# A change to a kernel

A Trainium2 kernel in raw Bass. Each change is traced through the code before it is run; then its result is given, and at the end why.

## The inputs

From the reference program:

~~~python
kernel_name = 'mk_gnn_resnorm_d2_gnn_r8_8383c6'
~~~

The reference program's inputs, by name, type and shape:

~~~text
x: float32 [6250, 256]
src: int32 [100000]
dst: int32 [100000]
edge_weight: float32 [100000]
L0_gnn_centers: float32 [64]
L0_gnn_widths: float32 [64]
L0_gnn_rbf_w1: float32 [64, 64]
L0_gnn_rbf_b1: float32 [64]
L0_gnn_rbf_w2: float32 [64, 64]
L0_gnn_rbf_b2: float32 [64]
L0_gnn_filt_w1: float32 [64, 256]
L0_gnn_filt_b1: float32 [256]
L0_gnn_filt_w2: float32 [256, 256]
L0_gnn_filt_b2: float32 [256]
L0_gnn_filt_w3: float32 [256, 256]
L0_gnn_filt_b3: float32 [256]
L0_gnn_node_w: float32 [256, 256]
L0_gnn_node_b: float32 [256]
L0_gnn_ln_g: float32 [256]
L0_gnn_ln_b: float32 [256]
L0_gnn_gate_w: float32 [256, 256]
L0_gnn_gate_b: float32 [256]
~~~

## The kernel

This version passes the check below. Parts that the changes do not touch are left out, as marked.

~~~python
import math
from contextlib import ExitStack
import concourse.bass as bass
import concourse.mybir as mybir
P = 128
N = 6250
H = 256
HALF = H // 2
R = 64
NB = -(-N // P)
NP = NB * P
E = 100000
GT = 4
SU = 6
EC = -(-E // (P * SU)) * SU
CA = EC * 11 // 30 // (2 * SU) * 2 * SU
COLS = (CA, EC - CA, EC)
# ... lines 18 to 21 left out
TILES = (ST[0] + ST[1], ST[2])
# ... lines 23 to 25 left out
GB = UNITS[1] - 2
GR = 3
NB2 = NB + NB % 2
assert UNITS[0] % 2 == 0 and GA % 2 == 0 and GB % 2 == 1 and GB + 1 < GA and GA + UNITS[2] < G0
assert G0 % 2 == 1 and G1 % 2 == 1 and GR + NB < GA and NB % 2 == 1
PAD_NODE = NP - 1
CB = 7
CHUNKS = NB // CB
ACW = HALF + 1
GW = GT * P // 2
# ... lines 36 to 44 stand in the diff
    f32, bf16, i32 = mybir.dt.float32, mybir.dt.bfloat16, mybir.dt.int32
    ALU, ACT = mybir.AluOpType, mybir.ActivationFunctionType
    y_rows = nc.dram_tensor("y_rows", (NP, H), f32).ap()
    x1_half = [nc.dram_tensor(f"x1_half{k}", (NP, HALF), f32).ap() for k in range(2)]
    records = [nc.dram_tensor(f"records{s}", (P * ST[s], 4), f32).ap() for s in range(3)]
    slot_rows = nc.dram_tensor("slot_rows", (2, TILES[0] * P), f32).ap()
    with ExitStack() as ctx:
        def sb(name, shape, dt=f32):
            return ctx.enter_context(nc.sbuf_tensor(name, shape, dt))
        def sem(name):
            return ctx.enter_context(nc.semaphore(name))
        lane = sb("lane", [P, P])
        ident = sb("ident", [P, P])
        before = sb("before", [P, P])
# ... lines 59 to 67 left out
        gws = sb("gws", [P, 2, H])
        gb = sb("gb", [P, 2, H])
# ... lines 70 to 77 left out
        agg = sb("agg", [P, NB * H])
# ... lines 79 to 89 left out
        A1 = 17 * EC
        arena1 = sb("arena1", [P, A1])
        at = 0
        def take(n):
            nonlocal at
            at += n
            return arena1[:, at - n:at]
        stage_rec = [take(4 * EC) for _ in range(2)]
        stage_adr = [take(EC).bitcast(i32) for _ in range(2)]
        key_i = [take(EC).bitcast(i32) for _ in range(2)]
# ... lines 100 to 106 stand in the diff
            nonlocal at2
            n = math.prod(shape)
            v = arena2[:, at2:at2 + n]
            at2 += n
            if len(shape) == 2:
                v = v.rearrange("p (a b) -> p a b", a=shape[0])
            if len(shape) == 3:
                v = v.rearrange("p (a b c) -> p a b c", a=shape[0], b=shape[1])
            return v
        gath = [ring(GT, H) for _ in range(2)]
        de = [ring(2, GW) for _ in range(2)]
        sq = ring(GW)
        th = [ring(GW) for _ in range(2)]
        up1 = ring(GW)
        rcp = ring(GW)
        rbf = [ring(GW) for _ in range(2)]
        s1 = [ring(GW) for _ in range(2)]
# ... lines 124 to 130 stand in the diff
        tile_no = arena2[:, 2 * CB * H:2 * CB * H + TILES[0]]
        reached = arena2[0:NB, 2 * CB * H + TILES[0]:2 * CB * H + 2 * TILES[0]]
        at2 = 2 * CB * H + 2 * TILES[0]
        eq1, run1, rank1 = ring(COLS[1]), ring(COLS[1]), ring(COLS[1])
        assert at2 <= 33 * GW
        RB = -(-max(ST[0], ST[1]) // P)
        rows_of_slots = sb("rows_of_slots", [P, 2, RB, P])
        msg2 = [(s2, s3)[k].rearrange("p a b -> p (a b)")[:, 0:GT * ACW].rearrange("p (t f) -> p t f", t=GT)
                for k in range(2)]
        hot = [sb(f"hot{k}", [P, GT, P]) for k in range(2)]
        idx = [sb(f"idx{k}", [P, GT], i32) for k in range(2)]
        sc_rec = [sb(f"sc_rec{k}", [P, SU, 4]) for k in range(2)]
# ... lines 143 to 148 stand in the diff
        rdeg = [sb(f"rdeg{k}", [P, NB]) for k in range(2)]
        ps = ctx.enter_context(nc.psum_tensor("ps", [P, 8, 512], f32))
        edges_in, weights_in = sem("edges_in"), sem("weights_in")
        default_set, default_out = sem("default_set"), sem("default_out")
        consts = sem("consts")
        carrier = sem("carrier")
        fused_mm, params_set, biases_set = sem("fused_mm"), sem("params_set"), sem("biases_set")
        counted, prefix_mm, tiles_set = sem("counted"), sem("prefix_mm"), sem("tiles_set")
        starts_mm, reached_set, table_mm, table_set = (
            sem("starts_mm"), sem("reached_set"), sem("table_mm"), sem("table_set"))
        envelope = sem("envelope")
        chain = sem("chain")
        sorted_key = sem("sorted_key")
        xt_in, y_mm, y_evac, y_out = sem("xt_in"), sem("y_mm"), sem("y_evac"), sem("y_out")
        sc_staged = sem("sc_staged")
        scattered = [[sem(f"scattered{k}{b}") for b in range(2)] for k in range(3)]
        rec_in = [sem(f"rec_in{s}") for s in range(3)]
        rank_chain = sem("rank_chain")
        rows_mm, rows_evac, rows_out = sem("rows_mm"), sem("rows_evac"), sem("rows_out")
        de_in = [sem(f"de_in{b}") for b in range(2)]
        squared, tanh_done, rbf_done = sem("squared"), sem("tanh_done"), sem("rbf_done")
        rbf_chain = sem("rbf_chain")
        l1_mm, l23_mm, l4_mm, l5_mm = sem("l1_mm"), sem("l23_mm"), sem("l4_mm"), sem("l5_mm")
        s1_done, s2_done, s3_done = sem("s1_done"), sem("s2_done"), sem("s3_done")
# ... lines 173 to 179 stand in the diff
        scaled = [sem(f"scaled{k}") for k in range(2)]
        agg2_mm = [sem(f"agg2_mm{k}") for k in range(2)]
        added2 = [sem(f"added2{k}") for k in range(2)]
        fv, fact, out_done = sem("fv"), sem("fact"), sem("out_done")
        block = ctx.enter_context(nc.Block())
        y_v = y_rows.rearrange("(c j p) n -> c p j n", p=P, j=CB)
        x_v = x.rearrange("(c j p) n -> c p j n", p=P, j=CB)
        out_v = out.rearrange("(c j p) n -> c p j n", p=P, j=CB)
        x1_v = [t.rearrange("(c j p) n -> c p j n", p=P, j=CB) for t in x1_half]
        xT_v = xT.rearrange("(k p) (c n) -> c p k n", p=P, c=CHUNKS)
        rec_v = [t.rearrange("(p t) f -> p t f", p=P) for t in records]
        def hold(eng, s, value):
            eng.wait_ge(s, value)
            eng.sem_inc(carrier)
        def pairs(eng, body, lo, hi):
# ... lines 195 to 200 stand in the diff
                body(c)
        def single(body, *groups):
            for g in groups:
                body(g, g // 2, g % 2)
        def all_groups(eng, body, n):
            single(body, 0, 1, 2)
            pairs(eng, body, 3, n - 3)
            single(body, n - 2, n - 1)
        def slot_uses(n, b):
            return (n + 1 - b) // 2
# ... lines 211 to 221 left out
        def _(sp):
            for t, d in ((key_i[0], src), (key_i[1], dst), (wt, wgt)):
                sp.dma_start(t, d).then_inc(edges_in, 16)
            for t, d in ((w2t, w2T), (f1s, f1), (col, cols), (r3, rows)):
                sp.dma_start(t[:, :], d).then_inc(weights_in, 16)
            for t, d in ((f2s, f2), (f3s, f3), (nws, node_w), (gws, gate_w)):
                sp.dma_start(t[:, :, :], d.rearrange("(k p) n -> p k n", p=P)).then_inc(weights_in, 16)
            for k in range(2):
                sp.dma_start(gb[:, k, :], ln_gb[k:k + 1, :].to_broadcast([P, H])).then_inc(weights_in, 16)
            sp.wait_ge(default_set, 5)
            for h in range(2):
                sp.dma_start(w1d[h * R:(h + 1) * R, h * R:(h + 1) * R], w1).then_inc(weights_in, 16)
            for s in range(3):
                sp.dma_start(rec_v[s], rec[0][:, 0:ST[s], :]).then_inc(default_out, 16)
            def y_step(c):
                sp.dma_start(xt_c, xT_v[c]).then_inc(xt_in, 16)
                sp.wait_ge(y_evac, 4 * c + 4)
                sp.dma_start(y_v[c], y_c).then_inc(y_out, 16)
            with sp.Fori(0, CHUNKS) as c:
                y_step(c)
            sp.wait_ge(y_out, 16 * CHUNKS)
            def load_part(s):
                for b in range(2):
                    sp.wait_ge(scattered[s][b], 16 * SU * slot_uses(UNITS[s], b))
                sp.dma_start(rec[0][:, TILE0[s]:TILE0[s] + ST[s], :], rec_v[s]).then_inc(rec_in[s], 16)
                sp.wait_ge(rows_evac, 4 * s + 4)
                full = ST[s] // P
                for f in range(2):
                    o = slot_rows[f, TILE0[s] * P:(TILE0[s] + ST[s]) * P]
                    sp.dma_start(o[0:full * P * P].rearrange("(j t l) -> t j l", t=P, l=P),
                                 rows_of_slots[:, f, 0:full, :]).then_inc(rows_out, 16)
                    sp.dma_start(o[full * P * P:ST[s] * P].rearrange("(t l) -> t l", l=P),
                                 rows_of_slots[0:ST[s] - full * P, f, full, :]).then_inc(rows_out, 16)
                sp.wait_ge(rows_out, 64 * s + 64)
            load_part(0)
            def load_de(g, q, b):
                if not (isinstance(g, int) and g < 2):
                    sp.wait_ge(rbf_done, g - 1)
                for f in range(2):
                    for h in range(2):
                        sp.dma_start(de[b][h * R:(h + 1) * R, f, :],
                                     slot_rows[f:f + 1, bass.ds(g * (GT * P) + h * GW, GW)].to_broadcast([R, GW])
                                     ).then_inc(de_in[b], 16)
            single(load_de, 0, 1, 2)
            pairs(sp, load_de, 3, GA - 2)
            single(load_de, GA - 1)
            load_part(1)
            single(load_de, GA)
            pairs(sp, load_de, GA + 1, G0 - 1)
# ... lines 271 to 282 stand in the diff
            sp.wait_ge(out_done, 16 * CHUNKS)
        @block.gpsimd
        def _(pool):
            nc.gpsimd.iota(lane[:, :], [[1, P]], base=0, channel_multiplier=0,
                           allow_small_or_imprecise_dtypes=True).then_inc(consts, 1)
            nc.gpsimd.iota(tile_no, [[1, TILES[0]]], base=0, channel_multiplier=0,
                           allow_small_or_imprecise_dtypes=True).then_inc(consts, 1)
            nc.gpsimd.memset(ones[:, :], 1.0).then_inc(consts, 1)
            nc.gpsimd.memset(ones3[:, :], 1.0).then_inc(consts, 1)
# ... lines 292 to 294 left out
            nc.gpsimd.affine_select(out=ident[:, :], in_=ones[:, :], compare_op=ALU.is_equal, fill=0.0,
                                    base=0, pattern=[[1, P]], channel_multiplier=-1).then_inc(consts, 1)
            nc.gpsimd.memset(agg[:, :], 0.0).then_inc(consts, 1)
            def scatter(s):
                def body(u, q, b):
                    hold(pool, sc_staged, 2 * u + 2 + 2 * sum(UNITS[:s]))
                    for t in range(SU):
                        pool.indirect_dma_start(
                            records[s], bass.IndirectOffsetOnAxis(ap=sc_adr[b][:, t:t + 1], axis=0),
                            sc_rec[b][:, t, :], None).then_inc(scattered[s][b], 16)
                return body
            def gather(g, q, b):
                hold(pool, idx_staged, g + 1)
                if not (isinstance(g, int) and g < 2):
                    hold(pool, msg_done, 2 * g - 2)
                for t in range(GT):
                    pool.indirect_dma_start(
                        gath[b][:, t, :], None, y_rows,
                        bass.IndirectOffsetOnAxis(ap=idx[b][:, t:t + 1], axis=0)).then_inc(gathered[b], 16)
            pool.wait_ge(default_out, 48)
            single(scatter(0), 0, 1, 2)
            pairs(pool, scatter(0), 3, UNITS[0] - 2)
            single(scatter(0), UNITS[0] - 1)
            single(scatter(1), 0, 1)
# ... lines 319 to 321 left out
            def gather_scatter_dst(g, q, b):
                gather(g, q, b)
                scatter(2)(g - GA, q - GA // 2, b)
            pool.wait_ge(y_out, 16 * CHUNKS)
            single(gather_scatter_src, 0, 1, 2)
            pairs(pool, gather_scatter_src, 3, GB - 1)
            single(gather, *range(GB, GA))
            single(gather_scatter_dst, GA, GA + 1, GA + 2)
            pairs(pool, gather_scatter_dst, GA + 3, GA + UNITS[2] - 1)
# ... lines 331 to 336 stand in the diff
                    hold(pool, idx2_staged[k], g + 1)
                    if not (isinstance(g, int) and g < 2):
                        hold(pool, scaled[k], g - 1)
                    for t in range(GT):
                        pool.indirect_dma_start(
                            gath[b][:, t, 0:HALF], None, x1_half[k],
                            bass.IndirectOffsetOnAxis(ap=idx[b][:, t:t + 1], axis=0)).then_inc(gathered2[k][b], 16)
                if k:
                    hold(pool, scaled[0], G0)
                all_groups(pool, gather2, GROUPS[k])
        @block.scalar
        def _(act):
            act.wait_ge(envelope, 1)
            nc.scalar.activation(run, eq, ACT.Sin).then_inc(envelope, 1)
            def y_evacuate(c):
                if not isinstance(c, int):
                    act.wait_ge(y_out, 16 * c)
                for j in range(4):
                    w = 2 if j < 3 else 1
                    act.wait_ge(y_mm, 4 * c + j + 1)
                    nc.scalar.activation(y_c[:, 2 * j:2 * j + w, :].rearrange("p a b -> p (a b)"),
                                         ps[:, j, 0:w * H], ACT.Copy).then_inc(y_evac, 1)
            chunks(act, y_evacuate)
            def stage(s):
                def body(u, q, b):
                    if not isinstance(u, int) or u >= 2:
                        hold(act, scattered[s][b], 16 * SU * q)
                    elif s:
                        hold(act, scattered[s - 1][b], 16 * SU * slot_uses(UNITS[s - 1], b))
                    nc.scalar.activation(sc_rec[b][:, :, :].rearrange("p a b -> p (a b)"),
                                         stage_rec[s // 2][:, bass.ds(u * (4 * SU) + 4 * COL0[s], 4 * SU)],
                                         ACT.Copy).then_inc(sc_staged, 1)
                    nc.scalar.activation(sc_adr[b][:, :], stage_adr[s // 2][:, bass.ds(u * SU + COL0[s], SU)],
                                         ACT.Copy).then_inc(sc_staged, 1)
                return body
            act.wait_ge(sorted_key, 1)
            single(stage(0), 0, 1, 2)
            pairs(act, stage(0), 3, UNITS[0] - 2)
            single(stage(0), UNITS[0] - 1)
            act.wait_ge(sorted_key, 2)
            single(stage(1), 0, 1)
            def evacuate_rows(s):
# ... lines 379 to 382 left out
                for f, j, w, bank, c in row_blocks(s):
                    if j == full - 1:
                        nc.scalar.activation(rows_of_slots[:, f, 0:full, :].rearrange("p a b -> p (a b)"),
                                             ps[:, bank, 0:full * P], ACT.Copy).then_inc(rows_evac, 1)
                    if j == full:
                        nc.scalar.activation(rows_of_slots[0:w, f, j, :], ps[0:w, bank, c:c + P],
                                             ACT.Copy).then_inc(rows_evac, 1)
            act.wait_ge(table_set, 3)
            evacuate_rows(0)
            def radial(g, q, b):
# ... lines 393 to 397 left out
                nc.scalar.activation(th[b], sq, ACT.Tanh, scale=zscale[:, 0:1]).then_inc(tanh_done, 1)
# ... lines 399 to 408 left out
            def silu3(g):
                for m in range(2):
                    act.wait_ge(l4_mm, 2 * g + m + 1)
                    nc.scalar.activation(s3[:, m, :], ps[:, 3 + m, :], ACT.Silu,
                                         bias=col[:, 5 + m:6 + m]).then_inc(s3_done, 1)
            def stage_idx(g, q, b):
                if not (isinstance(g, int) and g < 2):
                    hold(act, gathered[b], 16 * GT * q)
                nc.scalar.activation(idx[b][:, :], rec[0][:, bass.ds(g * GT, GT), 1],
                                     ACT.Copy).then_inc(idx_staged, 1)
# ... lines 419 to 440 left out
            single(act_group(1), 0, 1, 2)
            pairs(act, act_group(1), 3, GB - 1)
            single(act_group(0), GB)
            evacuate_rows(1)
            act.wait_ge(rec_in[1], 16)
            single(act_group(0), *range(GB + 1, GA))
            act.wait_ge(sorted_key, 3)
            single(act_group(2), GA, GA + 1, GA + 2)
            pairs(act, act_group(2), GA + 3, GA + UNITS[2] - 1)
            single(act_group(0), GA + UNITS[2], GA + UNITS[2] + 1)
# ... lines 451 to 474 stand in the diff
                    if not isinstance(g, int) or g >= 2:
                        hold(act, gathered2[k][b], 16 * GT * q)
                    elif k:
                        hold(act, gathered2[0][b], 16 * GT * slot_uses(G0, b))
                    nc.scalar.activation(idx[b][:, :], rec[k][:, bass.ds(g * GT, GT), 1],
                                         ACT.Copy).then_inc(idx2_staged[k], 1)
                all_groups(act, stage_idx2, GROUPS[k])
            with act.Fori(0, CHUNKS) as c:
                act.wait_ge(fv, FV * c + FV_VAR)
                nc.scalar.activation(std[:, :], var_eps[:, :], ACT.Sqrt).then_inc(fact, 1)
        @block.tensor
        def _(pe):
            mm = nc.tensor.matmul
            pe.wait_ge(weights_in, 16 * n_weights)
            pe.wait_ge(consts, 6)
            mm(ps[:, 4, 0:H], w2t[:, :], f1s[:, :], start=True, stop=True)
            for m in range(2):
                last = mm(ps[:, 5, m:m + 1], f1s[:, m * P:(m + 1) * P], col[0:R, 7:8], start=True, stop=True)
            last.then_inc(fused_mm, 1)
            pe.wait_ge(biases_set, 1)
            def y_product(c):
                pe.wait_ge(xt_in, 16 * c + 16)
                for j in range(CB):
                    if j % 2 == 0 and not isinstance(c, int):
                        pe.wait_ge(y_evac, 4 * c + j // 2 - 3)
                    o = ps[:, j // 2, (j % 2) * H:(j % 2 + 1) * H]
                    for k in range(2):
                        mm(o, xt_c[:, k, j * P:(j + 1) * P], nws[:, k, :], start=(k == 0), stop=False)
                    last = mm(o, ones3[:, :], bias3[:, 1, :], start=False, stop=True)
                    if j % 2 or j == CB - 1:
                        last.then_inc(y_mm, 1)
            def prefix(s):
                pe.wait_ge(counted, s + 1)
                mm(ps[:, 6, 0:NB], before[:, :], cnt[:, 0:NB], start=True, stop=True)
                mm(ps[:, 6, 64:64 + NB], ones[:, :], cnt[:, 0:NB], start=True, stop=True)
                mm(ps[0:NB, 6, 128:129], cnt[:, 0:NB], ones[:, 0:1], start=True, stop=True).then_inc(prefix_mm, 1)
                pe.wait_ge(tiles_set, s + 1)
                mm(ps[0:NB, 6, 130:131], before[0:NB, 0:NB], ntc[:, :], start=True, stop=True).then_inc(starts_mm, 1)
                pe.wait_ge(reached_set, s + 1)
                for bank, lo, hi in table_parts(s):
                    last = mm(ps[:, bank, 0:hi - lo], ones[0:NB, :], reached[:, lo:hi], start=True, stop=True)
                last.then_inc(table_mm, 1)
# ... lines 517 to 525 left out
            def part_rows(s):
                pe.wait_ge(rec_in[s], 16)
                for f, j, w, bank, c in row_blocks(s):
                    at = TILE0[s] + j * P
                    last = nc.tensor.transpose(ps[0:w, bank, c:c + P], rec[0][:, at:at + w, 2 + f], ident[:, :])
                last.then_inc(rows_mm, 1)
                pe.wait_ge(rows_evac, 4 * s + 4)
            part_rows(0)
            def layer1(g, q, b):
# ... lines 535 to 537 left out
                mm(ps[:, 0, 0:GW], w1d[:, :], rbf[b], start=True, stop=True).then_inc(l1_mm, 1)
            def layer23(g, q, b):
                pe.wait_ge(s1_done, g + 1)
                for m in range(2):
                    for h in range(2):
                        last = mm(ps[:, 1 + h, m * GW:(m + 1) * GW],
                                  w23[h * R:(h + 1) * R, m * P:(m + 1) * P],
                                  s1[b][h * R:(h + 1) * R, :], start=True, stop=True)
                last.then_inc(l23_mm, 1)
            def layer4(g):
                pe.wait_ge(s2_done, 2 * g + 2)
                for m in range(2):
                    for k in range(2):
                        last = mm(ps[:, 3 + m, :], f2s[:, k, m * P:(m + 1) * P], s2[:, k, :],
                                  start=(k == 0), stop=(k == 1))
                    last.then_inc(l4_mm, 1)
            def layer5(g):
                pe.wait_ge(s3_done, 2 * g + 2)
                for t in range(GT):
                    if t % 2 == 0 and not (isinstance(g, int) and g < 1):
                        pe.wait_ge(msg_done, 2 * g + t // 2 - 1)
                    o = ps[:, 5 + t // 2, (t % 2) * H:(t % 2 + 1) * H]
                    for k in range(2):
                        mm(o, s3[:, k, t * P:(t + 1) * P], f3s[:, k, :], start=(k == 0), stop=False)
                    last = mm(o, ones3[:, :], bias3[:, 0, :], start=False, stop=True)
                    if t % 2:
                        last.then_inc(l5_mm, 1)
            def aggregate(g, b):
                pe.wait_ge(hot_done, g + 1)
                for h in range(2):
                    pe.wait_ge(msg_done, 2 * g + h + 1)
                    if not (isinstance(g, int) and g == 0):
                        pe.wait_ge(added, 4 * g - 2 + 2 * h)
                    if h:
                        pe.wait_ge(s1_done, min(g + 3, G0) if isinstance(g, int) else g + 3)
                    for t in (2 * h, 2 * h + 1):
                        last = mm(ps[:, 7 * (1 - h), (t % 2) * H:(t % 2 + 1) * H], hot[b][:, t, :], msg[:, t, :],
                                  start=True, stop=True)
                    last.then_inc(agg_mm, 1)
# ... lines 577 to 586 left out
            pe_group(0, 0, 0, before_it=False)
            single(pe_group, 1, 2)
            pairs(pe, pe_group, 3, GB - 1)
            single(pe_group, GB)
            pe.wait_ge(msg_done, 2 * GB)
            pe.wait_ge(added, GT * GB)
            part_rows(1)
            single(pe_group, GB + 1)
            pairs(pe, pe_group, GB + 2, G0 - 3)
            single(pe_group, G0 - 2)
# ... lines 597 to 619 stand in the diff
                    pe.wait_ge(scaled[k], g + 1)
                    if not (isinstance(g, int) and g < 2):
                        pe.wait_ge(added2[k], GT * (g - 1))
                    for t in range(GT):
                        last = mm(ps[:, 2 * b + t // 2, (t % 2) * H:(t % 2) * H + ACW], hot[b][:, t, :],
                                  msg2[b][:, t, :], start=True, stop=True)
                        if t % 2:
                            last.then_inc(agg2_mm[k], 1)
                if k:
                    pe.wait_ge(added2[0], GT * G0)
                all_groups(pe, aggregate2, GROUPS[k])
        @block.vector
        def _(dve):
            V = nc.vector
            def stepper(s, start=0):
                n = [0]
                def step(ins):
                    n[0] += 1
                    ins.then_inc(s, 1)
                    dve.wait_ge(s, start + n[0])
                step.count = n
                return step
# ... lines 642 to 645 left out
            step = stepper(chain)
            dve.wait_ge(edges_in, 48)
            step(V.tensor_scalar(run, wt, 0.5 / CUTOFF, None, ALU.mult))
            step(V.scalar_tensor_tensor(eq, run, -1.0, run, ALU.mult, ALU.max))
            step(V.tensor_scalar(run, eq, ROUND, None, ALU.add))
            step(V.tensor_scalar(run, run, -ROUND, None, ALU.add))
            step(V.tensor_tensor(eq, eq, run, ALU.subtract))
            step(V.scalar_tensor_tensor(run, eq, -1.0, eq, ALU.mult, ALU.max))
            V.tensor_scalar(eq, run, -2.0 * math.pi, 0.5 * math.pi, ALU.mult, ALU.add).then_inc(envelope, 1)
# ... lines 655 to 657 left out
            step(V.scalar_tensor_tensor(srec[0][:, :, 3], run, 1.0, blk, ALU.add, ALU.mult))
# ... lines 659 to 668 left out
            def count(s):
                done = step.count[0]
                with dve.Fori(0, NB2 // 2) as i:
                    for j, scratch in enumerate((eq, run)):
                        dve.wait_ge(chain, done + 2 * i + (j - 1))
                        V.tensor_scalar(columns(s, scratch), columns(s, blk), lane[:, bass.ds(2 * i + j, 1)],
                                        None, ALU.is_equal, ALU.add,
                                        accum_out=cnt[:, bass.ds(2 * i + j, 1)]).then_inc(chain, 1)
                step.count[0] += NB2
                dve.wait_ge(chain, step.count[0])
# ... lines 679 to 694 left out
                for row, width in (((0, H), (1, ACW)) if s < 2 else ((2, ACW),)):
                    p = TROW[row]
                    for bank, lo, hi in table_parts(s):
                        last = V.tensor_scalar(table[p:p + 1, TILE0[s] + lo:TILE0[s] + hi],
                                               ps[p:p + 1, bank, 0:hi - lo], -1.0, float(width),
                                               ALU.add, ALU.mult)
                last.then_inc(table_set, 1)
                dve.wait_ge(table_set, s + 1)
            def ranks(s):
# ... lines 704 to 706 left out
                done = step.count[0]
                with dve.Fori(0, NB2 // 2) as i:
                    def after(n):
                        dve.wait_ge(chain, done + 8 * i + n)
# ... lines 711 to 714 left out
                    for j, (e, r, _) in enumerate(sets):
                        after(j + 1)
                        V.tensor_tensor_scan(r, e, e, offs[:, bass.ds(2 * i + j, 1)],
                                             ALU.add, ALU.max).then_inc(chain, 1)
                    for j, (e, r, _) in enumerate(sets):
                        after(j + 3)
                        V.tensor_tensor(r, r, e, ALU.mult).then_inc(chain, 1)
                    for j, (e, r, a) in enumerate(sets):
                        after(j + 5)
                        V.tensor_tensor(a, a, r, ALU.add).then_inc(chain, 1)
                step.count[0] += 4 * NB2
                dve.wait_ge(chain, step.count[0])
            def addresses(step, s, second_rank):
# ... lines 728 to 734 left out
                V.scalar_tensor_tensor(columns(s, stage_adr[s // 2]), lane_i, float(ST[s]), tile_i,
                                       ALU.mult, ALU.add).then_inc(sorted_key, 1)
# ... lines 737 to 744 left out
            V.tensor_scalar(zscale[:, :], zscale[:, :], 0.25, None, ALU.mult).then_inc(params_set, 1)
            dve.wait_ge(fused_mm, 1)
            V.tensor_copy(w23[:, :], ps[:, 4, 0:H])
            V.tensor_tensor(b23[:, :], ps[:, 5, 0:2], col[:, 3:5], ALU.add).then_inc(params_set, 1)
# ... lines 749 to 754 left out
            for k in (1, 2):
                o = r3b[1][:, :] if k == 1 else bias3[:, :, :].rearrange("p a b -> p (a b)")
                i = r3b[0][:, :] if k == 1 else r3b[1][:, :]
                last = V.scalar_tensor_tensor(o, part[k][:, :], ident[0:3, k:k + 1], i, ALU.mult, ALU.add)
                if k == 1:
                    step(last)
            last.then_inc(biases_set, 1)
# ... lines 762 to 771 left out
            def radial_basis(g, q, b):
                dve.wait_ge(tanh_done, g + 1)
                V.tensor_scalar(up1, th[b], 1.0, None, ALU.add).then_inc(rbf_chain, 1)
# ... lines 775 to 777 left out
                V.reciprocal(rcp, up1).then_inc(rbf_chain, 1)
# ... lines 779 to 781 left out
                V.scalar_tensor_tensor(rbf[b], rcp, -0.5, de[b][:, 1, :], ALU.add, ALU.mult).then_inc(rbf_done, 1)
# ... lines 783 to 786 left out
            def messages(g, q, b):
                dve.wait_ge(gathered[b], 16 * GT * q + 16 * GT)
                for h in range(2):
                    dve.wait_ge(l5_mm, 2 * g + h + 1)
                    V.tensor_tensor(msg[:, 2 * h:2 * h + 2, :].rearrange("p a b -> p (a b)"), ps[:, 5 + h, :],
                                    gath[b][:, 2 * h:2 * h + 2, :].rearrange("p a b -> p (a b)"),
                                    ALU.mult).then_inc(msg_done, 1)
# ... lines 794 to 799 left out
            def add_up(g):
                places = places_of(0, H, g)
                for t in range(GT):
                    if not (isinstance(g, int) and g == 0 and t == 0):
                        dve.wait_ge(added, GT * g + t)
                    dve.wait_ge(agg_mm, 2 * g + t // 2 + 1)
                    rows_of = agg[:, bass.ds(places[t], H)]
                    V.tensor_tensor(rows_of, rows_of, ps[:, 7 * (1 - t // 2), (t % 2) * H:(t % 2 + 1) * H],
                                    ALU.add).then_inc(added, 1)
            def rank_turn(g, n):
                at = g - GR
                dve.wait_ge(rank_chain, 4 * at + n + 1)
                ins = (V.tensor_scalar(eq, blk, lane[:, bass.ds(at, 1)], None, ALU.is_equal) if n == 0 else
                       V.tensor_tensor_scan(run, eq, eq, offs[:, bass.ds(at, 1)], ALU.add, ALU.max) if n == 1 else
                       V.tensor_tensor(run, run, eq, ALU.mult) if n == 2 else
                       V.tensor_tensor(rank, rank, run, ALU.add))
# ... lines 816 to 834 left out
            radial_basis(1, 0, 1)
            single(dve_group(before_it=False), 0)
            single(dve_group(), 1, 2)
            pairs(dve, dve_group(ranking=True), GR, GR + NB - 2)
            single(dve_group(ranking=True), GR + NB - 1)
            dve.wait_ge(rank_chain, 4 * NB + 1)
            addresses(stepper(rank_chain, 4 * NB + 1), 2, None)
            single(dve_group(), GR + NB)
            pairs(dve, dve_group(), GR + NB + 1, G0 - 3)
# ... lines 844 to 856 stand in the diff
                dve.sem_inc(carrier)
# ... lines 858 to 895 stand in the diff
                def scale(g, q, b):
                    dve.wait_ge(gathered2[k][b], 16 * GT * q + 16 * GT)
                    V.tensor_tensor(msg2[b][:, :, 0:HALF], gath[b][:, :, 0:HALF],
                                    rec[k][:, bass.ds(g * GT, GT), 2:3].to_broadcast([P, GT, HALF]),
                                    ALU.mult).then_inc(scaled[k], 1)
                def sums(g, b):
                    places = places_of(1 + k, ACW, g)
                    for t in range(GT):
                        if not (isinstance(g, int) and g == 0 and t == 0):
                            dve.wait_ge(added2[k], GT * g + t)
                        dve.wait_ge(agg2_mm[k], 2 * g + t // 2 + 1)
                        rows_of = acc[k][:, bass.ds(places[t], ACW)]
                        V.tensor_tensor(rows_of, rows_of,
                                        ps[:, 2 * b + t // 2, (t % 2) * H:(t % 2) * H + ACW],
                                        ALU.add).then_inc(added2[k], 1)
                def group2(g, q, b):
                    one_hot(k, g, b, hot2_done[k])
                    scale(g, q, b)
                    if not (isinstance(g, int) and g == 0):
# ... lines 915 to 917 left out
            step = stepper(chain, step.count[0])
            step.count[0] = 0
            for k in range(2):
                deg = acc[k].rearrange("p (n f) -> p n f", f=ACW)[:, :, HALF]
                step(V.tensor_scalar(rdeg[k][:, :], deg, 1.0, None, ALU.max))
                step(V.reciprocal(rdeg[k][:, :], rdeg[k][:, :]))
            def last_chunk(c):
                step = stepper(fv, FV * c)
                for k in range(2):
                    sums_of = acc[k][:, bass.ds(c * (CB * ACW), CB * ACW)].rearrange("p (j f) -> p j f", f=ACW)
                    last = V.tensor_tensor(by_block(last_c[1])[:, :, k * HALF:(k + 1) * HALF], sums_of[:, :, 0:HALF],
                                           rdeg[k][:, bass.ds(c * CB, CB), None].to_broadcast([P, CB, HALF]),
                                           ALU.mult)
                step(last)
                step(V.tensor_tensor(last_c[0], last_c[1], agg[:, bass.ds(c * (CB * H), CB * H)], ALU.add))
                moments(step, last_c[0])
                assert step.count[0] == FV_VAR
                dve.wait_ge(fact, c + 1)
                if not isinstance(c, int):
                    dve.wait_ge(out_done, 16 * c)
                normalise(step, last_c[2], last_c[0])
# ... lines 939 to 973 left out
~~~

## The check

Each version is built for the chip and then run in the instruction-level simulator with its race detector on. The run must end, and the outputs must be finite and agree with the reference within bounds. A version can fail by a data race, a semaphore race, a deadlock, NaN or inf, wrong values, a read of memory that it has not written, or a refusal by the build. The simulator fills memory that was never written with NaN and refuses most reads of bytes that still belong to an earlier tile. The race detector takes semaphore waits and drains, with what follows from them, as order. Queue order serves between TensorE's matmuls and transposes, except in the row-tile case below; on another engine it does not order a compute instruction's write after an earlier compute instruction's read, whatever the distance. It also counts as data races, when nothing orders them, two engines on one PSUM bank and 32-partition quadrant, reads included; two matmuls from different row tiles of one tiling mode into one bank and quadrant; and two Pool instructions in which different Q7 cores both read or both write the same 16 partitions, the cores being counted from each operand's start partition. A wait on an engine's compute instruction covers its earlier compute instructions. Most reads of SBUF or PSUM bytes last written under another tensor's name are refused, padding included.

## Change 1, to the kernel above

~~~diff
--- before.py
+++ after.py
@@ -36,9 +36,7 @@
 CUTOFF = 10.0
 EPS_W = 1e-5
 EPS_LN = 1e-5
-NV_VAR1, NV_OUT, NV_VAR2, NV = 4, 8, 13, 15
-NPE = 8
-NACT_STD, NACT_T, NACT_GATE, NACT_STD2, NACT = 1, 5, 9, 10, 11
+NV_RESIDUAL, NV_FINISH, NV_TURN = 3, 1, 7
 FV_VAR, FV = 5, 7
 ROUND = 1.5 * 2.0 ** 23
 def build(nc, x, xT, src, dst, wgt, cols, rows, ln_gb, w1, w2T, f1, f2, f3, node_w, gate_w, out):
@@ -100,7 +98,6 @@
         wt = take(EC)
         blk, eq, run, rank = take(EC), take(EC), take(EC), take(EC)
         acc = [arena1[:, k * NB * ACW:(k + 1) * NB * ACW] for k in range(2)]
-        chunk = [arena1[:, k * CB * H:(k + 1) * CB * H] for k in range(7)]
         arena2 = sb("arena2", [P, 33 * GW])
         at2 = 0
         def ring(*shape):
@@ -124,7 +121,11 @@
         s2 = ring(2, GT * P)
         s3 = ring(2, GT * P)
         msg = ring(GT, H)
-        assert at2 == 33 * GW and 17 * EC >= 7 * CB * H
+        assert at2 == 33 * GW and A1 >= 7 * CB * H
+        chunk = ([arena1[:, k * CB * H:(k + 1) * CB * H] for k in range(7)] +
+                 [arena2[:, k * CB * H:(k + 1) * CB * H] for k in range(4)])
+        x_c, h_c, o_c, x1_c = chunk[0:2], chunk[2:4], chunk[4:6], chunk[6:8]
+        tr_c, gate_c, res_c = chunk[8:11]
         last_c = [arena2[:, k * CB * H:(k + 1) * CB * H] for k in range(3)]
         xt_c = last_c[0].rearrange("p (k n) -> p k n", k=2)
         y_c = last_c[1].rearrange("p (j n) -> p j n", j=CB)
@@ -143,6 +144,10 @@
         sc_adr = [sb(f"sc_adr{k}", [P, SU], i32) for k in range(2)]
         stats = sb("stats", [P, CB, 6])
         mv = sb("mv", [P, CB, 2])
+        mv1 = [sb(f"mv1{b}", [P, CB, 2]) for b in range(2)]
+        rstd1 = [sb(f"rstd1{b}", [P, CB]) for b in range(2)]
+        var_eps1 = sb("var_eps1", [P, CB])
+        std1 = sb("std1", [P, CB])
         var_eps = sb("var_eps", [P, CB])
         std = sb("std", [P, CB])
         rstd = sb("rstd", [P, CB])
@@ -173,7 +178,13 @@
         idx_staged = sem("idx_staged")
         gathered = [sem(f"gathered{b}") for b in range(2)]
         hot_done, msg_done, agg_mm, added = sem("hot_done"), sem("msg_done"), sem("agg_mm"), sem("added")
-        x_in, nv, npe, nact, x1_out = sem("x_in"), sem("nv"), sem("npe"), sem("nact"), sem("x1_out")
+        x_in, x1_set, x1_kept, x1_out = sem("x_in"), sem("x1_set"), sem("x1_kept"), sem("x1_out")
+        nv = sem("nv")
+        var1_set, std1_set, rstd1_set, affine, normed = (
+            sem("var1_set"), sem("std1_set"), sem("rstd1_set"), sem("affine"), sem("normed"))
+        tr_mm, tr_evac, gate_mm, gate_evac, gated = (
+            sem("tr_mm"), sem("tr_evac"), sem("gate_mm"), sem("gate_evac"), sem("gated"))
+        var2_set, std2_set = sem("var2_set"), sem("std2_set")
         idx2_staged = [sem(f"idx2_staged{k}") for k in range(2)]
         gathered2 = [[sem(f"gathered2{k}{b}") for b in range(2)] for k in range(2)]
         hot2_done = [sem(f"hot2_done{k}") for k in range(2)]
@@ -195,6 +206,8 @@
             with eng.Fori((lo + 1) // 2, hi // 2 + 1) as i:
                 body(2 * i - 1, i - 1, 1)
                 body(2 * i, i, 0)
+        def by_block(t):
+            return t.rearrange("p (j n) -> p j n", j=CB)
         def chunks(eng, body):
             body(0)
             with eng.Fori(1, CHUNKS) as c:
@@ -271,12 +284,21 @@
             for b in range(2):
                 sp.wait_ge(scattered[2][b], 16 * SU * slot_uses(UNITS[2], b))
             sp.dma_start(rec[1][:, :, :], rec_v[2]).then_inc(rec_in[2], 16)
-            with sp.Fori(0, CHUNKS) as c:
-                sp.dma_start(chunk[0].rearrange("p (j n) -> p j n", j=CB), x_v[c]).then_inc(x_in, 16)
-                sp.wait_ge(nv, NV * c + NV)
+            def x_load(c, q, b):
+                sp.dma_start(x_c[b].rearrange("p (j n) -> p j n", j=CB), x_v[c]).then_inc(x_in, 16)
+            def x1_store(c, q, b):
+                sp.wait_ge(x1_set, c + 1)
                 for k in range(2):
-                    sp.dma_start(x1_v[k][c], chunk[5].rearrange("p (j n) -> p j n", j=CB)
+                    sp.dma_start(x1_v[k][c], x1_c[b].rearrange("p (j n) -> p j n", j=CB)
                                  [:, :, k * HALF:(k + 1) * HALF]).then_inc(x1_out, 16)
+            def x_turn(c, q, b):
+                sp.wait_ge(gated, c - 1)
+                x_load(c, q, b)
+                x1_store(c - 2, q - 1, b)
+            single(x_load, 0, 1)
+            single(x_turn, 2)
+            pairs(sp, x_turn, 3, CHUNKS - 1)
+            single(x1_store, CHUNKS - 2, CHUNKS - 1)
             with sp.Fori(0, CHUNKS) as c:
                 sp.wait_ge(fv, FV * c + FV)
                 sp.dma_start(out_v[c], last_c[2].rearrange("p (j n) -> p j n", j=CB)).then_inc(out_done, 16)
@@ -331,6 +353,23 @@
             single(gather, GA + UNITS[2], GA + UNITS[2] + 1)
             pairs(pool, gather, GA + UNITS[2] + 2, G0 - 3)
             single(gather, G0 - 2, G0 - 1)
+            def normalise_pool(c, q, b):
+                G = nc.gpsimd
+                hold(pool, rstd1_set, c + 1)
+                if not isinstance(c, int) or c >= 2:
+                    hold(pool, gated, c - 1)
+                for j in range(CB):
+                    last = G.tensor_scalar(by_block(o_c[b])[:, j, :], by_block(h_c[b])[:, j, :],
+                                           mv1[b][:, j, 0:1], rstd1[b][:, j:j + 1], ALU.subtract, ALU.mult)
+                last.then_inc(affine, 1)
+                hold(pool, affine, 2 * c + 1)
+                G.tensor_tensor(by_block(o_c[b]), by_block(o_c[b]), gb[:, 0:1, :].to_broadcast([P, CB, H]),
+                                ALU.mult).then_inc(affine, 1)
+                hold(pool, affine, 2 * c + 2)
+                G.tensor_tensor(by_block(o_c[b]), by_block(o_c[b]), gb[:, 1:2, :].to_broadcast([P, CB, H]),
+                                ALU.add).then_inc(normed, 1)
+            single(normalise_pool, 0)
+            pairs(pool, normalise_pool, 1, CHUNKS - 1)
             pool.wait_ge(x1_out, 32 * CHUNKS)
             for k in range(2):
                 def gather2(g, q, b):
@@ -451,24 +490,41 @@
             pairs(act, act_group(0), GA + UNITS[2] + 2, G0 - 3)
             single(act_group(0, 1), G0 - 2)
             single(act_group(0, 0), G0 - 1)
-            with act.Fori(0, CHUNKS) as c:
-                act.wait_ge(nv, NV * c + NV_VAR1)
-                nc.scalar.activation(std[:, :], var_eps[:, :], ACT.Sqrt).then_inc(nact, 1)
+            def std1_step(c):
+                act.wait_ge(var1_set, c + 1)
+                nc.scalar.activation(std1[:, :], var_eps1[:, :], ACT.Sqrt).then_inc(std1_set, 1)
+            def node_evac(c, q, b):
                 for j in range(4):
                     w = 4 * P if j < 3 else 2 * P
-                    act.wait_ge(npe, NPE * c + j + 1)
-                    nc.scalar.activation(chunk[3][:, j * 4 * P:j * 4 * P + w], ps[:, j, 0:w],
-                                         ACT.Copy).then_inc(nact, 1)
+                    act.wait_ge(tr_mm, 4 * c + j + 1)
+                    nc.scalar.activation(tr_c[:, j * 4 * P:j * 4 * P + w], ps[:, j, 0:w],
+                                         ACT.Copy).then_inc(tr_evac, 1)
+                if not isinstance(c, int) or c:
+                    act.wait_ge(gated, c)
                 for j in range(4):
                     w = 2 * H if j < 3 else H
-                    act.wait_ge(npe, NPE * c + 4 + j + 1)
-                    nc.scalar.activation(chunk[4][:, j * 2 * H:j * 2 * H + w], ps[:, 4 + j, 0:w],
-                                         ACT.Tanh, scale=0.5).then_inc(nact, 1)
-                act.wait_ge(nv, NV * c + NV_VAR2)
-                nc.scalar.activation(std[:, :], var_eps[:, :], ACT.Sqrt).then_inc(nact, 1)
-                hold(act, nv, NV * c + NV)
-                nc.scalar.activation(agg[:, bass.ds(c * (CB * H), CB * H)], chunk[5],
-                                     ACT.Copy).then_inc(nact, 1)
+                    act.wait_ge(gate_mm, 4 * c + j + 1)
+                    nc.scalar.activation(gate_c[:, j * 2 * H:j * 2 * H + w], ps[:, 4 + j, 0:w],
+                                         ACT.Tanh, scale=0.5).then_inc(gate_evac, 1)
+            def keep_x1(c, b):
+                hold(act, x1_set, c + 1)
+                nc.scalar.activation(agg[:, bass.ds(c * (CB * H), CB * H)], x1_c[b],
+                                     ACT.Copy).then_inc(x1_kept, 1)
+            def std2_step(c):
+                act.wait_ge(var2_set, c + 1)
+                nc.scalar.activation(std[:, :], var_eps[:, :], ACT.Sqrt).then_inc(std2_set, 1)
+            def act_turn(c, q, b):
+                if not isinstance(c, int) or c < CHUNKS - 1:
+                    std1_step(c + 1)
+                node_evac(c, q, b)
+                if not isinstance(c, int) or c:
+                    keep_x1(c - 1, 1 - b)
+                std2_step(c)
+            std1_step(0)
+            single(act_turn, 0)
+            pairs(act, act_turn, 1, CHUNKS - 3)
+            single(act_turn, CHUNKS - 2, CHUNKS - 1)
+            keep_x1(CHUNKS - 1, 0)
             act.wait_ge(rec_in[2], 16)
             for k in range(2):
                 def stage_idx2(g, q, b):
@@ -597,23 +653,30 @@
             pe_group(G0 - 1, G0 // 2, 0, after_it=False)
             layer5(G0 - 1)
             aggregate(G0 - 1, 0)
-            with pe.Fori(0, CHUNKS) as c:
-                pe.wait_ge(nv, NV * c + NV_OUT)
+            def node_products(c, q, b):
+                first = isinstance(c, int) and c == 0
+                pe.wait_ge(normed, c + 1)
                 for j in range(2 * CB):
+                    if j % 4 == 0 and not first:
+                        pe.wait_ge(tr_evac, 4 * c + j // 4 - 3)
                     last = nc.tensor.transpose(ps[:, j // 4, (j % 4) * P:(j % 4 + 1) * P],
-                                               chunk[2][:, j * P:(j + 1) * P], ident[:, :])
+                                               o_c[b][:, j * P:(j + 1) * P], ident[:, :])
                     if j % 4 == 3 or j == 2 * CB - 1:
-                        last.then_inc(npe, 1)
+                        last.then_inc(tr_mm, 1)
                 for j in range(CB):
                     if j % 2 == 0:
-                        pe.wait_ge(nact, NACT * c + NACT_STD + j // 2 + 1)
+                        pe.wait_ge(tr_evac, 4 * c + j // 2 + 1)
+                        if not first:
+                            pe.wait_ge(gate_evac, 4 * c + j // 2 - 3)
                     o = ps[:, 4 + j // 2, (j % 2) * H:(j % 2 + 1) * H]
                     for k in range(2):
-                        mm(o, chunk[3][:, (2 * j + k) * P:(2 * j + k + 1) * P], gws[:, k, :],
+                        mm(o, tr_c[:, (2 * j + k) * P:(2 * j + k + 1) * P], gws[:, k, :],
                            start=(k == 0), stop=False)
                     last = mm(o, ones3[:, :], bias3[:, 2, :], start=False, stop=True)
                     if j % 2 or j == CB - 1:
-                        last.then_inc(npe, 1)
+                        last.then_inc(gate_mm, 1)
+            single(node_products, 0)
+            pairs(pe, node_products, 1, CHUNKS - 1)
             for k in range(2):
                 def aggregate2(g, q, b):
                     pe.wait_ge(hot2_done[k], g + 1)
@@ -844,13 +907,9 @@
             single(dve_group(ahead=False), G0 - 2, G0 - 1)
             messages(G0 - 1, G0 // 2, 0)
             add_up(G0 - 1)
-            for k in range(2):
-                V.memset(msg2[k][:, :, HALF:ACW], 1.0)
             for b in range(2):
                 dve.wait_ge(scattered[2][b], 16 * SU * slot_uses(UNITS[2], b))
-            def by_block(t):
-                return t.rearrange("p (j n) -> p j n", j=CB)
-            def moments(step, src):
+            def moments(step, src, mv=mv, var_eps=var_eps, done=None):
                 for j in range(CB):
                     last = V.bn_stats(stats[:, j, :], by_block(src)[:, j, :])
                 step(last)
@@ -858,38 +917,69 @@
                 for j in range(CB):
                     last = V.bn_aggr(mv[:, j, :], stats[:, j, :])
                 step(last)
-                step(V.tensor_scalar(var_eps[:, :], mv[:, :, 1], EPS_LN, None, ALU.add))
-            def normalise(step, dst, src):
+                last = V.tensor_scalar(var_eps[:, :], mv[:, :, 1], EPS_LN, None, ALU.add)
+                if done is None:
+                    step(last)
+                else:
+                    last.then_inc(done, 1)
+            def normalise(step, dst, src, done=None):
                 step(V.reciprocal(rstd[:, :], std[:, :]))
                 for j in range(CB):
                     last = V.tensor_scalar(by_block(dst)[:, j, :], by_block(src)[:, j, :], mv[:, j, 0:1],
                                            rstd[:, j:j + 1], ALU.subtract, ALU.mult)
-                step(last)
-            def node_chunk(c):
-                step = stepper(nv, NV * c)
+                if done is None:
+                    step(last)
+                else:
+                    last.then_inc(done, 1)
+            def residual(step, c, b):
                 dve.wait_ge(x_in, 16 * c + 16)
-                step(V.tensor_tensor(chunk[1], chunk[0], agg[:, bass.ds(c * (CB * H), CB * H)], ALU.add))
-                moments(step, chunk[1])
-                assert step.count[0] == NV_VAR1
-                dve.wait_ge(nact, NACT * c + NACT_STD)
-                normalise(step, chunk[2], chunk[1])
-                step(V.tensor_tensor(by_block(chunk[2]), by_block(chunk[2]), gb[:, 0:1, :].to_broadcast([P, CB, H]), ALU.mult))
-                step(V.tensor_tensor(by_block(chunk[2]), by_block(chunk[2]), gb[:, 1:2, :].to_broadcast([P, CB, H]), ALU.add))
-                assert step.count[0] == NV_OUT
-                dve.wait_ge(nact, NACT * c + NACT_GATE)
-                step(V.scalar_tensor_tensor(chunk[6], chunk[4], 1.0, chunk[2], ALU.add, ALU.mult))
-                step(V.scalar_tensor_tensor(chunk[1], chunk[6], 0.5, chunk[0], ALU.mult, ALU.add))
-                moments(step, chunk[1])
-                assert step.count[0] == NV_VAR2
-                dve.wait_ge(nact, NACT * c + NACT_STD2)
-                if not isinstance(c, int):
-                    dve.wait_ge(x1_out, 32 * c)
-                    dve.wait_ge(nact, NACT * c)
-                normalise(step, chunk[5], chunk[1])
-                assert step.count[0] == NV
-            chunks(dve, node_chunk)
+                if not isinstance(c, int) or c >= 2:
+                    dve.wait_ge(normed, c - 1)
+                step(V.tensor_tensor(h_c[b], x_c[b], agg[:, bass.ds(c * (CB * H), CB * H)], ALU.add))
+                moments(step, h_c[b], mv1[b], var_eps1, var1_set)
+            def reciprocal1(c, b):
+                dve.wait_ge(std1_set, c + 1)
+                V.reciprocal(rstd1[b][:, :], std1[:, :]).then_inc(rstd1_set, 1)
+            def gate(step, c, b):
+                dve.wait_ge(normed, c + 1)
+                dve.wait_ge(gate_evac, 4 * c + 4)
+                step(V.scalar_tensor_tensor(gate_c, gate_c, 1.0, o_c[b], ALU.add, ALU.mult))
+                if not isinstance(c, int) or c:
+                    dve.wait_ge(x1_set, c)
+                V.scalar_tensor_tensor(res_c, gate_c, 0.5, x_c[b], ALU.mult, ALU.add).then_inc(gated, 1)
+                dve.wait_ge(gated, c + 1)
+                moments(step, res_c, done=var2_set)
+            def finish(step, c, b):
+                dve.wait_ge(std2_set, c + 1)
+                if not isinstance(c, int) or c >= 2:
+                    dve.wait_ge(x1_out, 32 * c - 32)
+                    dve.wait_ge(x1_kept, c - 1)
+                normalise(step, x1_c[b], res_c, done=x1_set)
+            def node_turn(c, q, b):
+                first, last = isinstance(c, int) and c == 0, isinstance(c, int) and c == CHUNKS - 1
+                step = stepper(nv, NV_RESIDUAL if first else NV_TURN * c + NV_RESIDUAL - NV_FINISH)
+                if not last:
+                    residual(step, c + 1, 1 - b)
+                if not first:
+                    finish(step, c - 1, 1 - b)
+                if not last:
+                    reciprocal1(c + 1, 1 - b)
+                gate(step, c, b)
+                assert first or last or step.count[0] == NV_TURN
+                return step
+            step = stepper(nv)
+            residual(step, 0, 0)
+            assert step.count[0] == NV_RESIDUAL
+            reciprocal1(0, 0)
+            single(node_turn, 0)
+            pairs(dve, node_turn, 1, CHUNKS - 3)
+            single(node_turn, CHUNKS - 2)
+            step = node_turn(CHUNKS - 1, CHUNKS // 2, 0)
+            finish(stepper(nv, NV_TURN * CHUNKS - 2), CHUNKS - 1, 0)
+            for k in range(2):
+                V.memset(msg2[k][:, :, HALF:ACW], 1.0)
             dve.wait_ge(x1_out, 32 * CHUNKS)
-            dve.wait_ge(nact, NACT * CHUNKS)
+            dve.wait_ge(x1_kept, CHUNKS)
             V.memset(arena1[:, 0:2 * NB * ACW], 0.0)
             dve.wait_ge(rec_in[2], 16)
             for k in range(2):
~~~

### Trace

1. Hunks in order.
 - Constants: NV_* and NACT_* are replaced by NV_RESIDUAL 3, NV_FINISH 1, NV_TURN 7.
 - Buffers: 11 chunks (7 in `arena1`, 4 in `arena2`), plus `mv1`, `rstd1`, `var_eps1`, `std1`.
 - Semaphores: `npe` and `nact` go, `nv` stays, and `x1_set`, `x1_kept`, `gated`, `normed`, `affine`, `rstd1_set`, `tr_*`, `gate_*`, `var*_set`, `std*_set` are new. `x_in` and `x1_out` stay single.
 - SP: `x_load`, `x1_store`, `x_turn` are double-buffered.
 - Pool: new `normalise_pool`.
 - ACT: evacuation and sqrt are reordered as turns, banks 0-7.
 - PE: transposes on banks 0-3, gate products on banks 4-7.
 - DVE: `residual`, `finish`, `reciprocal1`, `gate`; the memset of `msg2` moves after them.

2. Sizes. EC = 131*6 = 786, so A1 = 13362 words; 7*1792 = 12544 fits. `arena2` has 8448 words; 4*1792 = 7168 fits. New tiles take 14*3 + 7*2 + 7*2 = 70 words per partition, a small growth. `by_block` is now defined before all its users.

3. Step counts. `residual` takes 3 steps (add, bn_stats, bn_aggr), `finish` 1 (reciprocal), `gate` 3, total 7. Turn 0 starts at 3 and makes 3 + 3 = 6, ending at 9. Turn 1 starts at 7 + 3 - 1 = 9. Turn 6 starts at 44 and makes 1 + 3, ending at 48. The last finish starts at 7*7 - 2 = 47. Does turn 6 end at 47 or 48? Turn 1 covers 9 to 16 and turn c starts at 7c+2, so turn 6 starts at 44, makes 4 and ends at 48. The final stepper starts at 47, so its first wait is `nv >= 48`, already true before the reciprocal completes.

4. Is turn 6's count right? Turn 6 has no residual, so finish 1 plus gate's steps. Gate has `step(...)` on gate_c, then a `gated` increment without a step, then `moments(..., done=var2_set)` with bn_stats and bn_aggr stepped: 1 + 2 = 3. Turn 0 has residual 3 and gate 3, so 3 + 6 = 9. This confirms the start at 9 for turn 1.

5. The final start needs a second check. Residual(0) consumes 3. Turn 0 makes 6 (9), turns 1 to 5 make 35 (44), turn 6 makes 4 (48). NV_TURN*CHUNKS - 2 = 47. The final `step(V.reciprocal(rstd, std))` brings nv to 49 but waits for 48. So the following tensor_scalar instructions read `rstd` with no wait on the reciprocal. The Trainium skill's VectorE page says a same-engine read after write is unsafe without a semaphore. This is an unordered read after write on `rstd`, at the tail.

6. Deadlock, by hand. DVE turn 0: residual(1) needs load 1; gate(0) needs normed 1 and gate_evac 4. ACT turn 0: std1_step(1), node_evac(0), std2_step(0). DVE turn 1: residual(2) needs load 2, which SP issues after `gated >= 1`. Finish(0) needs std2_set 1. SP then waits x1_set 1. A middle turn, c=3: ACT waits gated 3 before the gate evacuation and x1_set 3 for keep_x1(2); DVE gave both before or without needing ACT's later work. The last keep_x1(6,0) needs x1_set 7, from the last finish. No cycle appears.

7. Buffer reuse in the middle. Load c into `x_c[b]` waits gated c-1, so gate(c-2) has read it. `h_c[b]` is rewritten after `normed >= c-1` by residual(c). `o_c[b]` is rewritten after gated c-1; gate_evac behind that covers PE's transposes. `res_c` is rewritten after `x1_set >= c`, closing its own-engine reads. `mv` and `rstd` lie behind the same wait. `std1` is rewritten after var1_set c+1, a later DVE instruction than reciprocal1(c-1). These close.

8. PSUM. Transposes of chunk 1 into bank 0 wait tr_evac 4*1 + 0 - 3 = 2? The expression is `4 * c + j // 4 - 3` = 1 at j=0, which is the evacuation of bank 0 in chunk 0. Gate bank 4 waits gate_evac 4 - 3 = 1. The banks close. Pool's operands are all SBUF, within its reach.

9. `x_in`. SP runs `single(x_load, 0, 1)`, two `dma_start(...).then_inc(x_in, 16)` with nothing between them. DVE's residual(0) does `dve.wait_ge(x_in, 16 * c + 16)` = 16. Can load 1's increments help meet 16? The Trainium skill's DMA page says each DMA posts up to 16 separate increments, that completion is not FIFO per issuing engine, and that two in-flight DMAs on one semaphore can satisfy the earlier wait too soon. Eight parts of load 0 and eight of load 1 make 16. Load 1's `x_c[1]` has no wait of its own, and no line orders it after residual(0). The old loop waited nv = NV*c + NV before the next load, which kept one in flight; that wait is gone. `gathered`, `scattered` and `de_in` are split by parity, while `x_in` is not. Load 2 is issued after gated 1, by which time residual(1) has waited 32, so only the first pair is exposed.

10. `x1_out`. Finish(c) waits 32c - 32, while stores of chunk c-1 may be in flight on the same semaphore. At c=2 it waits 32 for chunk 0, and store 1 was released by x1_set 2. The same fault recurs there.

11. Moved memset. `msg2[k]` starts in `s2` at word 5376 and `s3` at 6400; `res_c` spans 5376 to 7168. The last `normalise` reads `res_c` and increments x1_set without a wait, then `V.memset` writes word 5504 of the block that the first tensor_scalar reads. Queue order does not cover a write after a read on VectorE, so this is an unordered pair too, later than the `x_in` wait.

12. Weighing. Steps 5 and 11 give data races only at the end of the node phase. Step 9 is met at the phase's first wait: 16 on `x_in` with two loads outstanding, on every schedule in which SP runs on. Step 10 repeats that kind. The forecast is a semaphore race on `x_in`, with a data race as the alternative report.

Verdict before the run: it fails with a semaphore race (chance of passing: 3 in 100).

### Result

The version failed with a semaphore race.

~~~text
SemaphoreRace: DVE (I-4589) waits for semaphore $157 x_in >= 16, which can be met by SP (I-248) (incremented it to 16) and also by SP (I-249) (incremented it to 32): on hardware the wait may pass after either.
~~~

## Trying a fix

Step 9 found it: I-248 and I-249 are loads 0 and 1, taking `x_in` ($157) to 16 and 32, and I-4589 is the wait for 16 in `residual(0)`. Parity semaphores for `x_in` and `x1_out` cure it and step 10; the faults of steps 5 and 11 are mended too.

~~~diff
--- before.py
+++ after.py
@@ -179,5 +179,7 @@
         gathered = [sem(f"gathered{b}") for b in range(2)]
         hot_done, msg_done, agg_mm, added = sem("hot_done"), sem("msg_done"), sem("agg_mm"), sem("added")
-        x_in, x1_set, x1_kept, x1_out = sem("x_in"), sem("x1_set"), sem("x1_kept"), sem("x1_out")
+        x_in = [sem(f"x_in{b}") for b in range(2)]
+        x1_set, x1_kept = sem("x1_set"), sem("x1_kept")
+        x1_out = [sem(f"x1_out{b}") for b in range(2)]
         nv = sem("nv")
         var1_set, std1_set, rstd1_set, affine, normed = (
@@ -286,10 +288,10 @@
             sp.dma_start(rec[1][:, :, :], rec_v[2]).then_inc(rec_in[2], 16)
             def x_load(c, q, b):
-                sp.dma_start(x_c[b].rearrange("p (j n) -> p j n", j=CB), x_v[c]).then_inc(x_in, 16)
+                sp.dma_start(x_c[b].rearrange("p (j n) -> p j n", j=CB), x_v[c]).then_inc(x_in[b], 16)
             def x1_store(c, q, b):
                 sp.wait_ge(x1_set, c + 1)
                 for k in range(2):
                     sp.dma_start(x1_v[k][c], x1_c[b].rearrange("p (j n) -> p j n", j=CB)
-                                 [:, :, k * HALF:(k + 1) * HALF]).then_inc(x1_out, 16)
+                                 [:, :, k * HALF:(k + 1) * HALF]).then_inc(x1_out[b], 16)
             def x_turn(c, q, b):
                 sp.wait_ge(gated, c - 1)
@@ -371,5 +373,6 @@
             single(normalise_pool, 0)
             pairs(pool, normalise_pool, 1, CHUNKS - 1)
-            pool.wait_ge(x1_out, 32 * CHUNKS)
+            for b in range(2):
+                pool.wait_ge(x1_out[b], 32 * slot_uses(CHUNKS, b))
             for k in range(2):
                 def gather2(g, q, b):
@@ -908,4 +911,5 @@
             messages(G0 - 1, G0 // 2, 0)
             add_up(G0 - 1)
+            dve.wait_ge(added, GT * G0)
             for b in range(2):
                 dve.wait_ge(scattered[2][b], 16 * SU * slot_uses(UNITS[2], b))
@@ -933,5 +937,5 @@
                     last.then_inc(done, 1)
             def residual(step, c, b):
-                dve.wait_ge(x_in, 16 * c + 16)
+                dve.wait_ge(x_in[b], 8 * c + (16 - 8 * b))
                 if not isinstance(c, int) or c >= 2:
                     dve.wait_ge(normed, c - 1)
@@ -953,6 +957,6 @@
                 dve.wait_ge(std2_set, c + 1)
                 if not isinstance(c, int) or c >= 2:
-                    dve.wait_ge(x1_out, 32 * c - 32)
-                    dve.wait_ge(x1_kept, c - 1)
+                    dve.wait_ge(x1_out[b], 16 * c - 16 * b)
+                    dve.wait_ge(x1_kept, c)
                 normalise(step, x1_c[b], res_c, done=x1_set)
             def node_turn(c, q, b):
@@ -968,17 +972,18 @@
                 assert first or last or step.count[0] == NV_TURN
                 return step
-            step = stepper(nv)
-            residual(step, 0, 0)
-            assert step.count[0] == NV_RESIDUAL
+            first_step = stepper(nv)
+            residual(first_step, 0, 0)
+            assert first_step.count[0] == NV_RESIDUAL
             reciprocal1(0, 0)
             single(node_turn, 0)
             pairs(dve, node_turn, 1, CHUNKS - 3)
             single(node_turn, CHUNKS - 2)
-            step = node_turn(CHUNKS - 1, CHUNKS // 2, 0)
-            finish(stepper(nv, NV_TURN * CHUNKS - 2), CHUNKS - 1, 0)
+            node_turn(CHUNKS - 1, CHUNKS // 2, 0)
+            finish(stepper(nv, NV_TURN * CHUNKS - 1), CHUNKS - 1, 0)
+            for b in range(2):
+                dve.wait_ge(x1_out[b], 32 * slot_uses(CHUNKS, b))
+            dve.wait_ge(x1_kept, CHUNKS)
             for k in range(2):
                 V.memset(msg2[k][:, :, HALF:ACW], 1.0)
-            dve.wait_ge(x1_out, 32 * CHUNKS)
-            dve.wait_ge(x1_kept, CHUNKS)
             V.memset(arena1[:, 0:2 * NB * ACW], 0.0)
             dve.wait_ge(rec_in[2], 16)
~~~

Each load or store is issued after the wait on its semaphore's previous use; the final counts are 128 and 96. The last finish starts at 48, and the memsets follow their readers. Outer `step` keeps the `chain` count for `rdeg`. Waiting `x1_kept >= c` avoids minus 1 at chunk 0, and `std2_set` already implies it. The `added` wait orders the last sums. The risks are two more semaphores and a fault in left-out lines; a pass is likelier. Chance of passing: 77 in 100.

The patched version passed the check.

The run confirms the patch as a whole, not each hunk; it was not run on a chip. The patch cures the race and keeps double buffering. "Each load or store" overstates: a chunk's two stores share `x1_out[b]` with no wait between, and the waits count both. The wait for `x1_kept >= c` adds no order where the wait on `std2_set` already implies it. The `added` wait orders the last sum into `agg` before `residual(0)` reads `agg`, as a precaution: the last tile goes to the last block, outside chunk 0. The `msg2` memsets give up overlap with the last stores.

## Why change 1 failed

The rule is in the message and in the Trainium skill's DMA page: each engine posts its own share of the 16, so two DMAs in flight on one semaphore can fill the earlier wait. Before the change, `sp.wait_ge(nv, NV * c + NV)` followed each load and kept one in flight. A chip would be harmed too: the add into `h_c[0]` could read parts of `x_c[0]` that have not landed (not run).

The trace in hindsight. Step 9 decided it. Step 2 is false in "New tiles take 14*3 + 7*2 + 7*2 = 70 words": `mv1` takes 14*2, `rstd1` 7*2, `var_eps1` and `std1` 7 each, 56 in all. Step 5's 48 against a start of 47 and step 11's word 5504 hold on recount.

The result settles only `x_in`. The failing run reported nothing on the faults of steps 5, 10 and 11. The patched version has none of them: the last finish starts at 48, `x1_out[b]` is split, and the memset of `msg2` follows the wait on `x1_kept`.

The trace left out three things. Moving the `msg2` memsets left no VectorE instruction between the last `add_up` and the add of `residual(0)`, and no wait on the last `added` increment: `residual(0)` could read `agg` before that sum has landed only if the sum fell in chunk 0, and the last tile goes to the last block. `finish` in the dynamic turn 1 waits `x1_out` for 32 * 0 - 32 = -32 and `x1_kept` for -1; their effect is unknown, and in the patched version both values are 0. The line `step = node_turn(CHUNKS - 1, CHUNKS // 2, 0)` also rebinds the outer `step`, so `stepper(chain, step.count[0])` starts at 4 and the waits that follow the `rdeg` steps pass early; the patched version keeps the `chain` count.

To carry over. When a single-buffered DMA loop becomes double-buffered, check for each completion semaphore whether a DMA that a wait does not count can be issued with no order after that wait and none after the increments that it counts. Where loop trips are peeled, also recount every hand-set semaphore start value through the last trip, and check that no new name replaces a counter that later code reads.
